# A change to a kernel

A Trainium2 kernel in raw Bass. Each change is traced through the code before it is run; then its result is given, and at the end why.

## The inputs

From the reference program:

~~~python
kernel_name = 'mk_prb_d4_jaxref_r8_b40d29'
~~~

The reference program's inputs, by name, type and shape:

~~~text
L0_attn_x: float32 [16, 256, 128]
L0_attn_Wq: float32 [128, 128]
L0_attn_bq: float32 [128]
L0_attn_Wk: float32 [128, 128]
L0_attn_bk: float32 [128]
L0_attn_Wv: float32 [128, 128]
L0_attn_bv: float32 [128]
L0_attn_Wo: float32 [128, 128]
L0_attn_bo: float32 [128]
L0_ffn_weight: float32 [128, 128]
L0_ffn_alpha: float32 [1]
L0_ffn_bias: float32 [128]
L1_attn_norm_scale: float32 [128]
L1_attn_wq: float32 [128, 16, 64]
L1_attn_wk: float32 [128, 16, 64]
L1_attn_wv: float32 [128, 16, 64]
L1_attn_w_out: float32 [16, 64, 128]
L1_attn_b_out: float32 [128]
L1_ffn_gate_w: float32 [128, 8]
L1_ffn_gate_b: float32 [8]
L1_ffn_w1: float32 [8, 128, 512]
L1_ffn_w3: float32 [8, 128, 512]
L1_ffn_w2: float32 [8, 512, 128]
L2_attn_w_qkv: float32 [384, 128]
L2_attn_w_out: float32 [128, 128]
L2_ffn_Wr: float32 [128, 8]
L2_ffn_br: float32 [8]
L2_ffn_ln_g: float32 [128]
L2_ffn_ln_b: float32 [128]
L2_ffn_W1: float32 [8, 128, 512]
L2_ffn_b1: float32 [8, 512]
L2_ffn_W2: float32 [8, 512, 128]
L2_ffn_b2: float32 [8, 128]
L3_attn_W_kv_down: float32 [128, 128]
L3_attn_W_k_up: float32 [128, 128]
L3_attn_W_v_up: float32 [128, 128]
L3_attn_W_q: float32 [128, 128]
L3_attn_W_q_rope: float32 [128, 32]
L3_attn_W_k_rope: float32 [128, 32]
L3_attn_W_o: float32 [128, 128]
L3_ffn_gate_w: float32 [128, 8]
L3_ffn_gate_b: float32 [8]
L3_ffn_w1: float32 [8, 128, 512]
L3_ffn_b1: float32 [8, 512]
L3_ffn_w2: float32 [8, 512, 128]
L3_ffn_b2: float32 [8, 128]
L3_ffn_ws1: float32 [128, 512]
L3_ffn_bs1: float32 [512]
L3_ffn_ws2: float32 [512, 128]
L3_ffn_bs2: float32 [128]
~~~

## The kernel

This version passes the check below. Parts that the changes do not touch are left out, as marked.

~~~python
from contextlib import ExitStack
import numpy as np
import concourse.bass as bass
from concourse import mybir
ALU = mybir.AluOpType
ACT = mybir.ActivationFunctionType
AX = mybir.AxisListType
F32 = mybir.dt.float32
BF16 = mybir.dt.bfloat16
HALF = mybir.dt.float16
I32 = mybir.dt.int32
P = 128
SEQ = 256
CHUNK = 512
TILES = CHUNK // P
TOKENS = 16 * SEQ
ALL = TOKENS // P
NCH = TOKENS // CHUNK
# ... lines 19 to 47 left out
class Event:
    def __init__(self, sem, per):
        self.sem, self.per, self.base, total = sem, per, {}, 0
        for stage, steps in STAGES.items():
# ... lines 52 to 55 left out
    def wait(self, eng, stage, i, k=0):
        assert 0 <= k < self.per[stage], (stage, k)
        eng.wait_ge(self.sem, self.value(stage, i, k))
class Chain:
    def __init__(self, eng, event, stage, i):
        self.eng, self.event, self.stage, self.i, self.k = eng, event, stage, i, 0
    def link(self, ins):
        ins.then_inc(self.event.sem, 1)
        self.event.wait(self.eng, self.stage, self.i, self.k)
# ... lines 65 to 68 left out
    def settle(self):
        self.event.wait(self.eng, self.stage, self.i, self.k - 1)
# ... lines 71 to 87 left out
def build_program(nc, A, out):
    ctx = ExitStack()
    with ctx:
# ... lines 91 to 106 left out
        ident = sb("ident", [P, P])
        ident16 = sb("ident16", [P, P], BF16)
        mask16 = sb("mask16", [P, P], BF16)
        before = sb("before", [P, P])
# ... lines 111 to 125 left out
        w2t = sb("w2t", [P, 4, P])
# ... lines 127 to 139 left out
        w3o = region[:, 512:640]
# ... lines 141 to 213 left out
        o_tok, oT2 = tmp[:, 1, :], tmp[:, 0, :]
        ahead = {}
        for layer, free in ((2, wm), (3, wm2)):
# ... lines 217 to 221 left out
        acc = bank("acc")
# ... lines 223 to 226 left out
        misc = bank("misc")
# ... lines 228 to 257 left out
        proj_full = event("proj_full", L0=4, A1=8, A2=3, A3=8)
# ... lines 259 to 282 left out
        oT_made = event("oT_made", A1=8, A2=1, A3=1)
        moved = event("moved", A2=1, A3=4)
        sel_full = event("sel_full", A2=8, A3=8)
        stacked = event("stacked", A2=8, A3=8)
        masked = event("masked", A2=4, A3=4)
        o_scaled = event("o_scaled", A2=2, A3=2)
        o_turned = event("o_turned", A2=1, A3=1)
# ... lines 290 to 293 left out
        acc_full = event("acc_full", L0=1, A=1)
        yT_made = event("yT_made", L0=1, A1=1)
        y_turned = event("y_turned", L0=1, A1=1)
        x_made = event("x_made", L0=1, A=1, C=1)
# ... lines 298 to 312 left out
        def stage_closed(eng, stage):
            for engine_done in done.values():
                eng.wait_ge(engine_done, ORDER.index(stage) + 1)
        def parity_tiles(layer, b):
            return sum((SLOT_TILES[l] + 1 - b) // 2 for l in TOP if l < layer)
        def results_sent(eng, layer, b, tiles):
            count = tiles * 32 + 32 * parity_tiles(layer, b)
            if not (isinstance(count, int) and count == 0):
                eng.wait_ge(y_sent[b], count)
# ... lines 322 to 327 left out
        DOWN = {1: 2, 2: 1, 3: 2}
        def unit1(u):
            return u // 4, (u // 2) % 2, u % 2
        def last_chunk_apart(eng, chunk):
# ... lines 332 to 337 stand in the diff
        CONSTS = [(ident[:, :], "ident"), (mask32, "causal"), (head_sum, "head_sum"),
                  (head_pick[:, :], "head_pick"), (pick32[:, :, :], "expert_pick"), (rank_w[:, :], "rank_w"),
                  (cos_t[:, :], "cos_t"), (sin_t[:, :], "sin_t"), (before[:, :], "before"),
                  (before_e[:, :, :], "before_e"), (multiples[:, :], "multiples"), (tile_no[:, :], "tile_no"),
# ... lines 342 to 345 left out
        def _(sp):
# ... lines 347 to 353 left out
            x_src = A["L0_attn_x"].rearrange("b s d -> (b s) d").rearrange("(c t p) d -> c p t d", p=P, t=TILES)
            load(x[:, 0:TILES, :], x_src[0], x_in)
# ... lines 356 to 374 left out
            for c in range(1, NCH):
                load(x[:, TILES * c:TILES * (c + 1), :], x_src[c], x_in)
# ... lines 377 to 391 left out
            def feed_experts(layer):
                sp.wait_ge(rows_sent[layer], 16 * ALL * TOP[layer])
                stage_closed(sp, f"A{layer}")
                def step(s, half, b, first):
                    if not first:
                        xg_turned.wait(sp, f"M{layer}", s - 2)
                        dest_f_made.wait(sp, f"M{layer}", s - 2, 1)
                    sp.dma_start(xg_b[b], slot_rows[layer][bass.ds(s * SLOTS, SLOTS), :]
                                 .rearrange("(t p) c -> p t c", p=P)).then_inc(xg_in[b], 16)
                slot_tiles(sp, layer, step)
            def feed_combine(layer):
# ... lines 403 to 405 left out
                def step(c, half, b, first):
                    if not first:
                        x_made.wait(sp, f"C{layer}", c - 2)
                    for j in range(TOP[layer]):
                        sp.dma_start(qT[:, 2 * b + j, :].rearrange("p (t d) -> p t d", t=TILES),
                                     results[layer][bass.ds(c * CHUNK + TOKENS * j, CHUNK), :]
# ... lines 412 to 418 left out
            for dst, name in ((w3d, "W_kv_down"), (w3k, "W_k_up"), (w3v, "W_v_up"), (w3q, "W_q"), (w3o, "W_o"),
# ... lines 420 to 433 left out
            y_dst = out.rearrange("b s d -> (b s) d").rearrange("(c t p) d -> c p t d", p=P, t=TILES)
            for c in range(NCH):
                x_made.wait(sp, "C3", c)
                sp.dma_start(y_dst[c], x[:, TILES * c:TILES * (c + 1), :]).then_inc(y_out, 16)
            sp.wait_ge(y_out, 16 * NCH)
        @block.gpsimd
        def _(pool):
            pool.memset(pow_half[:, :], -0.5).then_inc(setup_g, 1)
            pool.wait_ge(setup_g, 1)
            def norms(layer):
# ... lines 444 to 450 left out
                ln_stats.wait(pool, before_stage, NCH - 1, 8)
                link(pool.tensor_scalar(rstd[:, 0, :], mv[:, :, 1], LN_EPS, None, ALU.add))
# ... lines 453 to 508 left out
        def _(act):
            def copy(dst, src):
                return act.activation(dst, src, ACT.Copy)
# ... lines 512 to 514 left out
            copy(cols[:, :], misc[:, 0:ROWS]).then_inc(setup_a, 1)
            act.wait_ge(setup_pe, 2)
            copy(tsum[:, 1:2], misc[:, 0:1]).then_inc(setup_a, 1)
            act.wait_ge(setup_pe, 3)
            copy(w2t[:, :, :], mo[0][:, :].rearrange("p (n i) -> p n i", n=4)).then_inc(setup_a, 1)
            act.wait_ge(setup_pe, 4)
            copy(w0f, misc[:, 0:P]).then_inc(setup_a, 1)
            act.wait_ge(setup_a, 5)
            def split(layer):
                act.wait_ge(exp_in[layer], 16 * len(split_from(layer)))
                for src, n in split_from(layer):
                    copy(experts[layer][:, 0, n, :], src).then_inc(hi_made, 1)
# ... lines 527 to 534 left out
            def finish(stage, i):
                acc_full.wait(act, stage, i, 0)
# ... lines 537 to 550 left out
            def turn_prob(stage, i, u):
# ... lines 552 to 554 left out
                copy(p16[u % 4][:, 0, :], pts[u % 2][:, :]).then_inc(probT_high.sem, 1)
# ... lines 556 to 572 left out
            copy(w1[:, 0, :], region[:, :]).then_inc(w1_high, 1)
            def router(layer):
                stage = f"R{layer}"
                def turned_chunk(i, first):
                    xn_turned.wait(act, stage, i)
                    if not first:
                        lg_full.wait(act, stage, i - 1)
                    copy(xnT[:, :], pt[:, :]).then_inc(xT_made.sem, 1)
                turned_chunk(0, True)
                with act.Fori(0, NCH - 1) as i:
# ... lines 583 to 591 left out
            def experts_act(layer):
                stage = f"M{layer}"
                last = SLOT_TILES[layer] - 1
                def turned_rows(s, b):
# ... lines 596 to 601 left out
                    else:
                        ins = copy(xb[:, b, 0, :], src)
                    ins.then_inc(xh_made.sem, 1)
                def hidden_high(s, h):
                    gated.wait(act, stage, s, 2 * h + 1)
                    copy(hb[:, h, 0, :], hids[0][:, h, :]).then_inc(hh_made.sem, 1)
                def keep_y(s, b):
                    down_done.wait(act, stage, s, 1)
                    copy(y_sb[:, b, :, :], (ob, misc)[b][:, 0:2 * P].rearrange("p (t d) -> p t d", t=2))\
# ... lines 611 to 613 left out
                def step(s, half, b, first):
                    end = isinstance(s, int) and s == last
                    start = isinstance(s, int) and s == 0
                    if layer > 1:
                        e = act.value_load(tile_ei[0:1, bass.ds(s, 1)], min_val=0, max_val=E - 1)
                    for h in range(2):
# ... lines 620 to 624 left out
                        else:
                            if not first:
                                hl_made.wait(act, stage, s - 2, h)
                            for f in range(2):
                                at = (ROW_B1_2 if layer == 2 else ROW_B1_3) + 2 * h + f
                                ins = act.activation(hids[b][:, h, SLOTS * f:SLOTS * (f + 1)],
                                                     sco[h][:, SLOTS * f:SLOTS * (f + 1)],
                                                     ACT.Relu if layer == 2 else ACT.Gelu,
                                                     bias=cols[:, bass.ds(e * FB + at, 1)])
                        ins.then_inc(act_made.sem, 1)
                        if h == 0:
                            if not (start or (isinstance(s, int) and s == 1)):
                                y_sent_before(act, b, half)
                                keep_y(s - 2, b)
                            if layer == 1 and not start:
                                if not first:
# ... lines 641 to 654 left out
                def y_sent_before(eng, b, half):
                    results_sent(eng, layer, b, half - 1)
# ... lines 657 to 665 left out
            def attention(layer):
                stage = f"A{layer}"
                def stack(i, n):
# ... lines 669 to 672 left out
                    copy(k_stack[:, g, :] if kind else q_raw, (acc if n == 0 else misc)[:, :]).then_inc(stacked.sem, 1)
# ... lines 674 to 676 left out
                def prepare(i, s):
                    if s == (21 if layer == 2 else 19):
                        xn_turned.wait(act, stage, i)
                        copy(ahead[layer]["xT"], acc[:, :]).then_inc(xT_made.sem, 1)
                    if layer == 2:
                        if s == 23:
                            high(i, 0, 0, misc, SCALE2)
                            high(i, 2, 1, acc, 1.0)
# ... lines 685 to 688 left out
                    else:
                        if s == 21:
                            proj_full.wait(act, stage, i, 0)
                            copy(cT3, acc[:, :]).then_inc(proj_read_a.sem, 1)
                        if s == 22:
                            high(i, 0, 1, misc, SCALE3)
                        if s == 25:
                            high(i, 2, 4, acc, 1.0)
                        if s == 30:
# ... lines 698 to 704 stand in the diff
                            prob_turned.wait(act, stage, i, s - 3)
                        g, b, j = unit2(s)
                        for qt in range(2):
                            lo, hi = 128 * qt, 128 + 256 * qt
                            ins = act.activation(prob[:, s % 3, lo:hi], scos[s % 3][:, lo:hi], ACT.Exp,
# ... lines 710 to 718 stand in the diff
                    if layer == 3:
                        for s in range(FB):
                            sh_up.wait(act, stage, i, s)
                            if s >= 2:
# ... lines 723 to 733 stand in the diff
            vb = [sco[0], sco[1], pt, ob]
            def q_evac(i, j):
                q_full.wait(act, "A1", i, j)
                act.activation(q16[:, j % 2, 0, :], misc[:, :], ACT.Copy, scale=SCALE1).then_inc(q_high.sem, 1)
            def k_evac(i, j):
                k_full.wait(act, "A1", i, j)
                copy(k16[:, j % 2, 0, :], misc[:, :]).then_inc(k_high.sem, 1)
# ... lines 741 to 747 left out
            def keep_values(i):
                for n in range(8):
                    proj_full.wait(act, "A1", i, n)
                    copy(v16[:, n // 2, 0, 512 * (n % 2):512 * (n % 2) + 512], vb[n % 4][:, :])\
                        .then_inc(proj_read_a.sem, 1)
            def chunk(i, more):
                for s in range(UNITS + 5):
                    if s >= 8 and s % 4 == 0:
                        j = (s - 8) // 4
                        av_full.wait(act, "A1", i, 4 * j + 3)
                        if j >= 2:
                            out_done.wait(act, "A1", i, j - 2)
                        copy(o16[:, j % 2, 0, :], ob[:, :]).then_inc(oT_high.sem, 1)
                    if s < UNITS:
                        if s % 4 == 0 and s // 4 + 1 < 8:
                            q_evac(i, s // 4 + 1)
                        if s % 4 == 2 and s // 4 + 1 < 8:
                            k_evac(i, s // 4 + 1)
                        exps("A1", i, s)
                    if 2 <= s < UNITS + 2:
                        turn_prob("A1", i, s - 2)
                    if more:
                        prepare(i + 1, s)
                finish("A1", i)
                if more:
                    keep_values(i + 1)
# ... lines 774 to 776 left out
            last_chunk_apart(act, chunk)
# ... lines 778 to 795 left out
        def _(pe):
            def mm(dst, lhsT, rhs, start, stop):
                return pe.matmul(dst, lhsT, rhs, start=start, stop=stop)
            def mm3(dst, left, right, start, stop):
                mm(dst, left(0), right(0), start, False)
                mm(dst, left(1), right(0), False, False)
                return mm(dst, left(0), right(1), False, stop)
            pe.wait_ge(const_in, 16 * N_CONST)
            pe.transpose(misc[:, 0:ROWS], rows[:, :], ident[0:ROWS, 0:ROWS]).then_inc(setup_pe, 1)
            pe.wait_ge(setup_a, 2)
            pe.wait_ge(setup_v, 1)
            mm(misc[:, 0:1], ones[:, :], tsum[:, 0:1], True, True).then_inc(setup_pe, 1)
            pe.wait_ge(att_in[0], 16 * N_ATT[0])
            for n in range(4):
                ins = pe.transpose(mo[0][:, n * P:(n + 1) * P], w2raw[:, n, :], ident[:, :])
            ins.then_inc(setup_pe, 1)
            pe.wait_ge(setup_v, 6)
            pe.transpose(misc[:, 0:P], tern[:, 2, :], ident[:, :]).then_inc(setup_pe, 1)
            pe.wait_ge(setup_a, 5)
            def turn_x(stage, i, dst=misc):
                xn_made.wait(pe, stage, i, 3)
                for t in range(TILES):
                    ins = pe.transpose(dst[:, t * P:(t + 1) * P], xn[:, t, :], ident[:, :])
                ins.then_inc(xn_turned.sem, 1)
            def finish(stage, i):
                yT_made.wait(pe, stage, i, 0)
                for t in range(TILES):
                    ins = pe.transpose(misc[:, t * P:(t + 1) * P], yT[:, t * P:(t + 1) * P], ident[:, :])
                ins.then_inc(y_turned.sem, 1)
            def router(layer):
                stage = f"R{layer}"
                stage_closed(pe, ORDER[ORDER.index(stage) - 1])
                def turn_chunk(i, first):
                    xn_made.wait(pe, stage, i, 7)
                    if not first:
                        xT_made.wait(pe, stage, i - 1)
                    for t in range(TILES):
                        ins = pe.transpose(pt[:, t * P:(t + 1) * P], xn[:, t, :], ident[:, :])
                    ins.then_inc(xn_turned.sem, 1)
                def logits(i):
                    xT_made.wait(pe, stage, i)
                    for t in range(TILES):
                        ins = mm(misc[:, bass.ds(i * (TILES * E) + t * E, E)], xnT[:, t * P:(t + 1) * P],
# ... lines 839 to 841 left out
                with pe.Fori(0, NCH - 1) as i:
                    turn_chunk(i + 1, False)
                    logits(i)
                logits(NCH - 1)
# ... lines 846 to 849 left out
                mm(misc[:, 0:ALL * E], before[:, :], chosen, True, True)
                mm(misc[:, ALL * E:2 * ALL * E], ones[:, :], chosen, True, True).then_inc(ranks_full.sem, 1)
                pe.sem_inc(done["pe"], 1)
                stage_closed(pe, f"T{layer}")
            def experts_pe(layer):
# ... lines 855 to 858 left out
                def expert(s):
                    return pe.value_load(tile_ei[0:1, bass.ds(s, 1)], min_val=0, max_val=E - 1)
                def turn_rows(s, b, half, start):
# ... lines 862 to 864 left out
                    for t in range(2):
                        ins = pe.transpose(pt[:, SLOTS * b + P * t:SLOTS * b + P * (t + 1)], xg_b[b][:, t, 0:P],
                                           ident[:, :])
                    ins.then_inc(xg_turned.sem, 1)
                def up(s, b, h, e, start):
                    if h == 0:
                        xl_made.wait(pe, stage, s, xl_last)
                    for n, bank_, full in ((0, sco[h], up_full), (1, mo[h], gate_full))[:2 if layer == 1 else 1]:
# ... lines 873 to 877 left out
                        for f in range(2):
                            at = (2 * h + f) * P
                            ins = mm3(bank_[:, SLOTS * f:SLOTS * (f + 1)],
                                      lambda hl: w[:, hl, n, bass.ds(e * (FB * P) + at, P)],
                                      lambda hl: xb[:, b, hl, :], True, True)
                        ins.then_inc(full.sem, 1)
                def down(s, b, h, e, start):
# ... lines 885 to 888 left out
                    for t in range(2):
                        y = dst[:, P * t:P * (t + 1)]
                        if h == 0 and layer > 1:
                            for hl in range(2):
                                mm(y, pick16[:, bass.ds(e * P, P)], b2[:, layer - 2, hl, :], t == 0 and hl == 0, False)
                        for f in range(2):
                            at = (2 * h + f) * P
                            ins = mm3(y, lambda hl: hb[:, h, hl, SLOTS * f + P * t:SLOTS * f + P * (t + 1)],
                                      lambda hl: w[:, hl, DOWN[layer], bass.ds(e * (FB * P) + at, P)],
# ... lines 898 to 902 left out
                def step(s, half, b, e_before, e, load_next):
                    end = isinstance(s, int) and s == last
                    start = isinstance(s, int) and s == 0
                    e_next = None
                    for h in range(2):
# ... lines 908 to 910 left out
                        if not start:
                            down(s - 1, 1 - b, h, e_before, isinstance(s, int) and s <= 2)
# ... lines 913 to 915 left out
                def run(s, half, count):
                    e_before, e = None if isinstance(s, int) and s == 0 else expert(s - 1), expert(s)
# ... lines 918 to 922 left out
                with pe.Fori(0, (last - 6) // 4) as i:
# ... lines 924 to 928 left out
            def turn_prob(stage, i, u):
# ... lines 930 to 932 left out
                for kt in range(2):
                    for qt in range(2):
# ... lines 935 to 940 left out
                        ins = mm(pts[u % 2][:, dst:dst + P], prob[:, u % 3, src:src + P], scale_d[:, u % 2, qt, :],
                                 True, True)
                ins.then_inc(prob_turned.sem, 1)
            def attention(layer):
# ... lines 945 to 951 left out
                def project(dst, w, src):
                    mm(dst[:, :], w, src, True, True).then_inc(proj_full.sem, 1)
                def values(dst, src, w):
                    for t in range(TILES):
                        ins = mm(dst[:, t * P:(t + 1) * P], src[:, t * P:(t + 1) * P], w, True, True)
# ... lines 957 to 959 left out
                def select(i, n):
                    g, kind = n // 2, n % 2
                    dst = acc if n == 0 else misc
                    if n >= 2:
                        stacked.wait(pe, stage, i, n - 1)
                    mm(dst[:, :], pick_rows[:, 2 * kind, g, :, :].rearrange("p r c -> p (r c)"),
                       parts[:, 2 * kind, :], True, False)
                    mm(dst[:, :], pick_rows[:, 2 * kind + 1, g, :, :].rearrange("p r c -> p (r c)"),
                       parts[:, 2 * kind + 1, :], False, True).then_inc(sel_full.sem, 1)
                def prepare(i, s):
                    if s == (20 if layer == 2 else 18):
                        if not isinstance(i, int):
                            x_made.wait(pe, stage, i - 2)
                        turn_x(stage, i, acc)
                    if layer == 2:
                        if s == 22:
                            xT_made.wait(pe, stage, i)
                            if not isinstance(i, int):
                                stacked.wait(pe, stage, i - 1, 7)
                            project(misc, w2t[:, 0, :], xT)
                            project(acc, w2t[:, 1, :], xT)
                        if s == 25:
                            proj_read_v.wait(pe, stage, i, 0)
                            values(misc, xT, w2t[:, 2, :])
                            proj_read_v.wait(pe, stage, i, 1)
                            select(i, 0)
                        if s == 27:
                            proj_read_v.wait(pe, stage, i, 2)
                            select(i, 1)
                    else:
                        if s == 20:
                            xT_made.wait(pe, stage, i)
                            project(acc, w3d, xT)
                        if s == 21:
                            if not isinstance(i, int):
                                stacked.wait(pe, stage, i - 1, 7)
                            project(misc, w3q, xT)
                        if s == 22:
                            proj_read_a.wait(pe, stage, i, 0)
                            rope(acc, 0, xT)
                        if s == 24:
                            proj_read_v.wait(pe, stage, i, 0)
                            rope(misc, 1, xT)
                            proj_read_v.wait(pe, stage, i, 1)
                            project(acc, w3k, cT3)
# ... lines 1005 to 1007 left out
                        if s == 27:
                            proj_read_v.wait(pe, stage, i, 6)
                            rope(acc, 3, cT3)
# ... lines 1011 to 1019 left out
                def scores(i, u):
# ... lines 1021 to 1026 left out
                    for qt in range(2):
                        dst = scos[u % 3][:, 128 * qt:128 + 256 * qt]
                        q0, w = SEQ * b + 128 * qt, 128 + 128 * qt
                        mm(dst, q_stack[:, g % 2, j, q0:q0 + P], k_stack[:, g, SEQ * b:SEQ * b + w], True, False)
                        if layer == 3:
                            mm(dst, turned_q[:, q0:q0 + P], turned_k[:, SEQ * b:SEQ * b + w], False, False)
                        ins = mm(scos[u % 3][:, 256 * qt:256 * qt + 128], ident16[:, :], mask16[:, :], False, True)
                    ins.then_inc(s_full.sem, 1)
                def turn(i, u):
# ... lines 1036 to 1038 left out
                    for at in (0, 128, 256):
                        ins = pe.transpose(pts[u % 2][:, at:at + P], prob[:, u % 3, at:at + P], ident[:, :])
                    ins.then_inc(prob_turned.sem, 1)
                def average(i, u):
                    g, b, j = unit2(u)
                    c = 8 * (4 * g + j)
                    probT_made.wait(pe, stage, i, u)
                    for qt in range(2):
                        dst = ob[:, P * (2 * b + qt) + c:P * (2 * b + qt) + c + 8]
                        for kt in range(qt + 1):
# ... lines 1049 to 1062 stand in the diff
                        if 2 <= s < UNITS + 2:
                            turn(i, s - 2)
                        if s >= 3:
                            average(i, s - 3)
                    if more:
                        stacked.wait(pe, stage, i + 1, 1)
                    if layer == 3:
                        for t in range(TILES):
                            mm(acc[:, P * t:P * (t + 1)], ones[0:1, :], bs2_row, t == 0, False)
                        exp_made.wait(pe, stage, i, UNITS - 1)
                        for s in range(FB + 1):
                            if s < FB:
                                if s >= 2:
                                    sh_act.wait(pe, stage, i, s - 2)
                                mm(sco[s % 2][:, :], ws1[:, s * P:(s + 1) * P], xnT[:, :], True, True)\
                                    .then_inc(sh_up.sem, 1)
                            if s >= 1:
                                sh_act.wait(pe, stage, i, s - 1)
                                for t in range(TILES):
# ... lines 1082 to 1099 stand in the diff
                for n, dst in enumerate((sco[0], sco[1], pt)):
                    mm(dst[:, :], w0[:, n, :], xnT[:, :], True, True).then_inc(proj_full.sem, 1)
                mm(acc[:, :], w0f, xnT[:, :], True, False)
                proj_read_a.wait(pe, "L0", i, 3)
                mm(ob[:, :], head_sum, qT[:, 1, :], True, True).then_inc(proj_full.sem, 1)
                proj_read_v.wait(pe, "L0", i, 1)
                mm(acc[:, :], w0[:, 3, :], oT[:, 0, :], False, True).then_inc(acc_full.sem, 1)
# ... lines 1107 to 1140 left out
            def av(i, u):
                j, h, b = unit1(u)
                if u % 4 == 0 and j:
                    oT_made.wait(pe, "A1", i, j - 1)
# ... lines 1145 to 1151 left out
            def out_proj(i, j):
                oT_made.wait(pe, "A1", i, j)
                mm3(acc[:, :], w1_block(W1O, j), lambda hl: o16[:, j % 2, hl, :], j == 0, j == 7)\
                    .then_inc((acc_full if j == 7 else out_done).sem, 1)
            def prepare(i, s):
                if s == 30:
                    if not isinstance(i, int):
# ... lines 1159 to 1165 left out
            def chunk(i, more):
                proj_read_v.wait(pe, "A1", i, 7)
                for s in range(UNITS + 6):
                    if s < UNITS:
                        if s % 4 == 0 and s // 4 + 1 < 8:
                            q_proj(i, s // 4 + 1)
                        if s % 4 == 2 and s // 4 + 1 < 8:
                            k_proj(i, s // 4 + 1)
                        scores(i, s)
                    if more:
                        prepare(i + 1, s)
                    if 2 <= s < UNITS + 2:
                        turn_prob("A1", i, s - 2)
                    if 4 <= s < UNITS + 4:
                        av(i, s - 4)
                    if s >= 9 and s % 4 == 1:
                        out_proj(i, (s - 9) // 4)
                if more:
                    for n in range(4):
                        values(i + 1, n)
                    k_made.wait(pe, "A1", i + 1, 0)
                finish("A1", i)
                if more:
                    for n in range(4, 8):
                        values(i + 1, n)
# ... lines 1191 to 1194 left out
            last_chunk_apart(pe, chunk)
# ... lines 1196 to 1209 left out
        def _(dve):
# ... lines 1211 to 1222 left out
            dve.tensor_tensor(bias0[:, :], cols[:, COL["L0_attn_bo"]:COL["L0_attn_bo"] + 1],
                              cols[:, COL["L0_ffn_bias"]:COL["L0_ffn_bias"] + 1], ALU.add).then_inc(setup_v, 1)
            dve.tensor_copy(ident16[:, :], ident[:, :]).then_inc(setup_v, 1)
# ... lines 1226 to 1238 left out
            def measure(stage, i):
# ... lines 1240 to 1249 left out
                dve.tensor_copy(mv[:, bass.ds(i * TILES, TILES), :], mv4).then_inc(ln_stats.sem, 1)
# ... lines 1251 to 1261 left out
            def finish(stage, i):
                y_turned.wait(dve, stage, i, 0)
                dst = x[:, bass.ds(i * TILES, TILES), :]
                dve.tensor_tensor(dst, dst, misc[:, :].rearrange("p (t d) -> p t d", t=TILES), ALU.add)\
                    .then_inc(x_made.sem, 1)
# ... lines 1267 to 1276 left out
            def router(layer):
# ... lines 1278 to 1289 left out
                lg_full.wait(dve, stage, NCH - 1)
                dve.tensor_tensor(lg[:, 0, :, :], misc[:, 0:ALL * E].rearrange("p (t e) -> p t e", t=ALL),
                                  across(rb[:, layer - 1, :]), ALU.add).then_inc(lg_made.sem, 1)
                lg_made.wait(dve, f"T{layer}", 0)
                xn_made.wait(dve, stage, NCH - 1, 7)
# ... lines 1295 to 1360 left out
            def experts_dve(layer):
# ... lines 1362 to 1377 left out
                def gate(s, h, hid=hids[0]):
# ... lines 1379 to 1381 left out
                    dve.scalar_tensor_tensor(out=hid[:, h, :], in0=hids[1][:, h, :], scalar=1.0, in1=sco[h][:, :],
                                             op0=ALU.add, op1=ALU.mult).then_inc(gated.sem, 1)
# ... lines 1384 to 1386 left out
                def place(s, b):
# ... lines 1388 to 1391 left out
                    dve.tensor_tensor(f, f, xg_b[b][:, :, ID_COL], ALU.add).then_inc(dest_f_made.sem, 1)
# ... lines 1393 to 1430 left out
            def combine(layer):
                stage = f"C{layer}"
                stage_closed(dve, f"M{layer}")
                before_layer = {1: 0, 2: TOP[1], 3: TOP[1] + TOP[2]}[layer] * NCH // 2 * 16
                def step(c, half, b, first):
                    dve.wait_ge(yc_in[b], half * (16 * TOP[layer]) + (16 * TOP[layer] + before_layer))
                    for j in range(TOP[layer]):
                        for t in range(TILES):
                            tile = c * TILES + t
                            xt = x[:, bass.ds(tile, 1), :].rearrange("p a d -> p (a d)")
                            last = dve.scalar_tensor_tensor(out=xt, in0=qT[:, 2 * b + j, t * P:(t + 1) * P],
                                                            scalar=gate_w[:, j, bass.ds(tile, 1)], in1=xt,
                                                            op0=ALU.mult, op1=ALU.add)
# ... lines 1444 to 1446 left out
                    last.then_inc(x_made.sem, 1)
                    if layer < 3:
                        x_made.wait(dve, stage, c)
# ... lines 1450 to 1462 left out
            def row_scale(stage, i, u):
# ... lines 1464 to 1468 left out
                for qt in range(2):
                    ins = dve.tensor_scalar(scale_d[:, u % 2, qt, :], ident[:, :], rrow[:, u % 4, qt:qt + 1],
                                            None, ALU.mult)
                ins.then_inc(scale_made.sem, 1)
            def attention(layer):
# ... lines 1474 to 1491 left out
                def rotated_parts(i, first, dst, low_rows):
                    proj_read_v.wait(dve, stage, i, first - 1)
                    take(dve.tensor_tensor(rotated, rot[:, 0, :], rot[:, 1, :], ALU.add))
                    proj_read_v.wait(dve, stage, i, first)
                    take(dve.tensor_copy(dst, rotated))
                    proj_read_v.wait(dve, stage, i, first + 1)
# ... lines 1498 to 1507 left out
                def prepare(i, s):
                    if s == (19 if layer == 2 else 17):
                        normalise(stage, i, to_xn, 1, 0)
                    if layer == 2:
                        if s == 24:
                            low(i, 0, misc, scale)
                            low(i, 2, acc, 1.0)
# ... lines 1515 to 1518 left out
                    else:
                        if s == 23:
                            low(i, 0, misc, scale)
                            times(i, 0, acc, 2, scale)
# ... lines 1523 to 1525 left out
                        if s == 26:
                            low(i, 2, acc, 1.0)
                        if s == 27:
                            times(i, 0, misc, 5, 1.0)
                        if s == 28:
                            times(i, 1, acc, 6, 1.0)
# ... lines 1532 to 1536 left out
                def advance(i):
# ... lines 1538 to 1541 left out
                        dve.tensor_copy(turned_q, after["q"]).then_inc(moved.sem, 1)
                        dve.tensor_copy(turned_k, after["k"]).then_inc(moved.sem, 1)
                    dve.tensor_copy(v2, after["v"].rearrange("p (t d) -> p t d", t=TILES)).then_inc(moved.sem, 1)
                def keep_turned(i, u):
                    prob_turned.wait(dve, stage, i, u)
# ... lines 1547 to 1559 stand in the diff
                    exp_made.wait(dve, stage, i, UNITS - 1)
                    dve.reciprocal(rsum, sums).then_inc(o_scaled.sem, 1)
                    o_scaled.wait(dve, stage, i, 0)
                    av_full.wait(dve, stage, i, UNITS - 1)
                    dve.tensor_tensor(o_tok.rearrange("p (h c) -> p h c", c=8), ob[:, :].rearrange("p (h c) -> p h c", c=8),
                                      rsum.rearrange("p t (h o) -> p (t h) o", o=1)
                                      .broadcast_to([P, TILES * HEADS, 8]), ALU.mult).then_inc(o_scaled.sem, 1)
                    if more:
# ... lines 1568 to 1581 stand in the diff
            dve.wait_ge(rstd_made, 1)
            with dve.Fori(0, NCH) as i:
                normalise("L0", i, to_xn, 1, 0)
                proj_read_a.wait(dve, "L0", i, 1)
                dve.tensor_tensor(qT[:, 0, :], oT[:, 0, :], yT, ALU.add).then_inc(proj_read_v.sem, 1)
# ... lines 1587 to 1589 left out
                x_made.wait(dve, "L0", i)
# ... lines 1591 to 1623 left out
            def chunk(i, more):
                for s in range(UNITS + 5):
                    if s >= 8 and s % 4 == 0:
                        j = (s - 8) // 4
                        oT_high.wait(dve, "A1", i, j)
                        dve.tensor_tensor(o16[:, j % 2, 1, :], ob[:, :], o16[:, j % 2, 0, :], ALU.subtract)\
                            .then_inc(oT_made.sem, 1)
                    if s < UNITS:
                        if s % 4 == 1 and s // 4 + 1 < 8:
                            q_low(i, s // 4 + 1)
                        if s % 4 == 3 and s // 4 + 1 < 8:
                            k_low(i, s // 4 + 1)
                        row_max("A1", i, s)
                    if 1 <= s <= UNITS:
                        row_scale("A1", i, s - 1)
                    if 3 <= s < UNITS + 3:
                        u = s - 3
                        probT_high.wait(dve, "A1", i, u)
                        dve.tensor_tensor(p16[u % 4][:, 1, :], pts[u % 2][:, :], p16[u % 4][:, 0, :], ALU.subtract)\
                            .then_inc(probT_made.sem, 1)
                    if more:
                        prepare(i + 1, s)
                if more:
                    for n in range(4):
                        values_low(i + 1, n)
                finish("A1", i)
                if more:
                    for n in range(4, 8):
                        values_low(i + 1, n)
# ... lines 1653 to 1656 left out
            last_chunk_apart(dve, chunk)
            x_made.wait(dve, "A1", NCH - 1)
# ... lines 1659 to 1664 left out
            x_made.wait(dve, "A2", NCH - 1)
# ... lines 1666 to 1671 left out
            x_made.wait(dve, "A3", NCH - 1)
# ... lines 1673 to 1683 left out
def constants():
# ... lines 1685 to 1691 left out
    return {
        "ident": np.eye(P, dtype=f32),
# ... lines 1694 to 1697 left out
        "rank_w": np.broadcast_to(np.arange(E, 0, -1, dtype=f32), (P, E)).copy(),
        "before": np.triu(np.ones((P, P), f32), 1),
        "before_e": np.broadcast_to(np.tril(np.ones((E, E), f32), -1), (P, E, E)).copy(),
        "multiples": np.broadcast_to(np.arange(0, TOKENS, SLOTS, dtype=f32), (P, TOKENS // SLOTS)).copy(),
# ... lines 1702 to 1724 left out
~~~

## The check

Each version is built for the chip and then run in the instruction-level simulator with its race detector on. The run must end, and the outputs must be finite and agree with the reference within bounds. A version can fail by a data race, a semaphore race, a deadlock, NaN or inf, wrong values, a read of memory that it has not written, or a refusal by the build. The simulator fills memory that was never written with NaN and refuses most reads of bytes that still belong to an earlier tile. The race detector takes semaphore waits and drains, with what follows from them, as order. Queue order serves between TensorE's matmuls and transposes, except in the row-tile case below; on another engine it does not order a compute instruction's write after an earlier compute instruction's read, whatever the distance. It also counts as data races, when nothing orders them, two engines on one PSUM bank and 32-partition quadrant, reads included; two matmuls from different row tiles of one tiling mode into one bank and quadrant; and two Pool instructions in which different Q7 cores both read or both write the same 16 partitions, the cores being counted from each operand's start partition. A wait on an engine's compute instruction covers its earlier compute instructions. Most reads of SBUF or PSUM bytes last written under another tensor's name are refused, padding included.

## Change 1, to the kernel above

~~~diff
--- before.py
+++ after.py
@@ -332,6 +332,11 @@
             with eng.Fori(0, NCH - 1) as i:
                 chunk(i, True)
             chunk(NCH - 1, False)
+        def ends_apart(eng, chunk):
+            chunk(0, True, True)
+            with eng.Fori(0, NCH - 2) as i:
+                chunk(i + 1, False, True)
+            chunk(NCH - 1, False, False)
         AHEAD = 17
         def unit2(u):
             return u // 8, (u // 4) % 2, u % 4
@@ -698,7 +703,10 @@
                             stack(i, 0)
                         if s == 31:
                             stack(i, 1)
-                def chunk(i, more):
+                def keep_output(i):
+                    o_turned.wait(act, stage, i)
+                    copy(oT2, misc[:, :]).then_inc(oT_made.sem, 1)
+                def chunk(i, first, more):
                     for s in range(UNITS):
                         nmax_made.wait(act, stage, i, s)
                         if s >= 3:
@@ -710,9 +718,11 @@
                                                  bias=nmax[:, s % 4, qt:qt + 1],
                                                  accum_out=sums[:, 2 * b + qt, 4 * g + j:4 * g + j + 1])
                         ins.then_inc(exp_made.sem, 1)
-                        if s % 8 == 1 and g < 3:
+                        if s == 0 and not first:
+                            keep_output(i - 1)
+                        if s % 8 == 2 and g < 3:
                             stack(i, 2 * g + 2)
-                        if s % 8 == 4 and g < 3:
+                        if s % 8 == 5 and g < 3:
                             stack(i, 2 * g + 3)
                         if more:
                             prepare(i + 1, s)
@@ -723,11 +733,10 @@
                                 sh_down.wait(act, stage, i, s - 2)
                             act.activation(shared_h[:, s % 2, :], sco[s % 2][:, :], ACT.Gelu,
                                            bias=cols[:, ROW_BS1 + s:ROW_BS1 + s + 1]).then_inc(sh_act.sem, 1)
-                    o_turned.wait(act, stage, i)
-                    copy(oT2, misc[:, :]).then_inc(oT_made.sem, 1)
                 for s in range(AHEAD, UNITS):
                     prepare(0, s)
-                last_chunk_apart(act, chunk)
+                ends_apart(act, chunk)
+                keep_output(NCH - 1)
             stage_closed(act, "L0")
             router(1)
             act.wait_ge(blank_sent, 16 * 4 * len(TOP))
@@ -1049,14 +1058,29 @@
                             ins = mm(dst, probT[:, u % 2, (256 if kt else P * qt):(256 if kt else P * qt) + P],
                                      v2[:, 2 * b + kt, c:c + 8], kt == 0, kt == qt)
                     ins.then_inc(av_full.sem, 1)
-                def chunk(i, more):
+                def turn_output(i):
+                    o_scaled.wait(pe, stage, i, 1)
+                    for t in range(TILES):
+                        ins = pe.transpose(misc[:, t * P:(t + 1) * P], o_tok[:, t * P:(t + 1) * P], ident[:, :])
+                    ins.then_inc(o_turned.sem, 1)
+                def project_output(i):
+                    oT_made.wait(pe, stage, i)
+                    for t in range(TILES):
+                        ins = mm(acc[:, P * t:P * (t + 1)], oT2[:, P * t:P * (t + 1)], w2t[:, 3, :] if layer == 2 else w3o,
+                                 layer == 2 and t == 0, t == TILES - 1)
+                    ins.then_inc(acc_full.sem, 1)
+                def chunk(i, first, more):
                     moved.wait(pe, stage, i, moved.per[stage] - 1)
                     for s in range(UNITS + 3):
                         if s < UNITS:
                             scores(i, s)
-                            if s % 8 == 0 and s // 8 < 3:
+                            if s == 0 and not first:
+                                turn_output(i - 1)
+                            if s == 1 and not first:
+                                project_output(i - 1)
+                            if s % 8 == 1 and s // 8 < 3:
                                 select(i, 2 * (s // 8) + 2)
-                            if s % 8 == 3 and s // 8 < 3:
+                            if s % 8 == 4 and s // 8 < 3:
                                 select(i, 2 * (s // 8) + 3)
                             if more:
                                 prepare(i + 1, s)
@@ -1082,18 +1106,11 @@
                                     ins = mm(acc[:, P * t:P * (t + 1)], shared_h[:, (s - 1) % 2, P * t:P * (t + 1)],
                                              ws2[:, s - 1, :], False, False)
                                 ins.then_inc(sh_down.sem, 1)
-                    o_scaled.wait(pe, stage, i, 1)
-                    for t in range(TILES):
-                        ins = pe.transpose(misc[:, t * P:(t + 1) * P], o_tok[:, t * P:(t + 1) * P], ident[:, :])
-                    ins.then_inc(o_turned.sem, 1)
-                    oT_made.wait(pe, stage, i)
-                    for t in range(TILES):
-                        ins = mm(acc[:, P * t:P * (t + 1)], oT2[:, P * t:P * (t + 1)], w2t[:, 3, :] if layer == 2 else w3o,
-                                 layer == 2 and t == 0, t == TILES - 1)
-                    ins.then_inc(acc_full.sem, 1)
                 for s in range(AHEAD, UNITS):
                     prepare(0, s)
-                last_chunk_apart(pe, chunk)
+                ends_apart(pe, chunk)
+                turn_output(NCH - 1)
+                project_output(NCH - 1)
             with pe.Fori(0, NCH) as i:
                 turn_x("L0", i)
                 xT_made.wait(pe, "L0", i, 0)
@@ -1547,13 +1564,20 @@
                     if u >= 2:
                         av_full.wait(dve, stage, i, u - 2)
                     dve.tensor_copy(probT[:, u % 2, 0:384], pts[u % 2][:, 0:384]).then_inc(probT_made.sem, 1)
-                def chunk(i, more):
+                def add_output(i):
+                    acc_full.wait(dve, stage, i)
+                    dst = x[:, bass.ds(i * TILES, TILES), :]
+                    dve.tensor_tensor(dst, dst, acc[:, :].rearrange("p (t d) -> p t d", t=TILES), ALU.add)\
+                        .then_inc(x_made.sem, 1)
+                def chunk(i, first, more):
                     for s in range(UNITS + 2):
                         if s < UNITS:
                             row_max(stage, i, s)
+                        if s == 2 and not first:
+                            add_output(i - 1)
                         if s >= 2:
                             keep_turned(i, s - 2)
-                        if s % 8 == 2 and s // 8 < 3:
+                        if s % 8 == 3 and s // 8 < 3:
                             mask(i, s // 8 + 1)
                         if more and s < UNITS:
                             prepare(i + 1, s)
@@ -1568,14 +1592,11 @@
                         if layer == 3:
                             sh_up.wait(dve, stage, i, FB - 1)
                         advance(i + 1)
-                    acc_full.wait(dve, stage, i)
-                    dst = x[:, bass.ds(i * TILES, TILES), :]
-                    dve.tensor_tensor(dst, dst, acc[:, :].rearrange("p (t d) -> p t d", t=TILES), ALU.add)\
-                        .then_inc(x_made.sem, 1)
                 for s in range(AHEAD, UNITS):
                     prepare(0, s)
                 advance(0)
-                last_chunk_apart(dve, chunk)
+                ends_apart(dve, chunk)
+                add_output(NCH - 1)
             dve.wait_ge(x_in, 16 * NCH)
             with dve.Fori(0, NCH) as i:
                 measure("N0", i)
~~~

### Trace

1. Hunks in order.
   - `ends_apart`: chunk 0 is peeled with the Python integer 0, `Fori(0, NCH - 2)` runs `chunk(i + 1, False, True)`, and the last chunk is separate.
   - ACT: `keep_output(i)` (reads `misc`, writes `oT2`, increments `oT_made`) moves from the end of chunk i to s == 0 of chunk i+1. Stacks move from s%8 == 1, 4 to 2, 5.
   - PE: `turn_output` (writes `misc`) runs at s == 0 and `project_output` (writes `acc`) at s == 1 of the next chunk. Selects move from s%8 == 0, 3 to 1, 4.
   - DVE: `add_output` (reads `acc`, updates `x`, increments `x_made`) runs at s == 2 of the next chunk. `mask` moves from s%8 == 2 to 3.
   - Each engine has a tail for chunk NCH-1. NCH = 4096/512 = 8, so the loop has 6 trips over chunks 1 to 6.

2. Does the deferred handshake close into a cycle? In chunk 1, PE issues `scores(1,0)` and then `turn_output(0)`, which waits for `o_scaled` (0,1). DVE issues that instruction at the end of chunk 0, before its own `row_max(1,0)`. ACT does `exps` 0 and then `keep_output(0)`, which waits for `o_turned`. PE does `scores(1,1)`, then `project_output(0)`, which waits for `oT_made`. DVE does `row_max` 0, 1, 2 and then `add_output(0)`, which waits for `acc_full`. PE reaches that increment at s == 1 and goes on to `scores(1,2)`. No cycle appears in the printed lines.

3. Is `misc` free at `turn_output(i-1)`? The last users are `select(i,1)` and its copy. PE ran `stacked.wait(pe, stage, i + 1, 1)` at the end of the earlier chunk, so they are finished. `select(i,2)` at s == 1 writes `misc` after `project_output` waited for `oT_made`, which is the ACT read of `misc`. Closed.

4. Does anything write `acc` between the shared-expert sums of layer 3 and the deferred projection, which has start False there? Between them PE issues `scores(i,0)`, `turn_output` into `misc`, and `scores(i,1)`; `select(i,0)` into `acc` ran in the earlier chunk's `prepare`. The partial sum survives. `acc` is next written by `turn_x(stage, i, acc)`, at s == 20 in layer 2 and s == 18 in layer 3. In the loop its argument is i+2, and `x_made.wait(pe, stage, i - 2)` becomes a wait on chunk i, whose `add_output` ran at s == 2. In the last chunk, `mm(acc..., bs2_row...)` follows `average`, whose `probT_made` comes from `keep_turned(i,0)`, issued by DVE after `add_output`. Closed.

5. Buffers that the removed end-of-chunk waits protected:
   - `sums`: ACT's chunk i+1 `exps` waits for `nmax_made`, a later DVE instruction than the `reciprocal` that reads `sums`.
   - `ob`: `average(i+1,0)` waits for `probT_made`, also later on DVE than the read of `ob`.
   - `o_tok`, `rsum`: DVE rewrites them at the end of chunk i+1, after `acc_full` of chunk i, which follows the transposes that read `o_tok`. The `rsum` read by the `o_tok` instruction precedes those transposes through `o_scaled`.
   - `oT2`: `keep_output(i)` waits for `o_turned` of i, a PE instruction later than `project_output(i-1)`.

   All of these are ordered.

6. What does peeling do to `prepare`? Its guards read `if not isinstance(i, int):`. Formerly chunk 0 ran inside `Fori(0, NCH - 1)`, so `prepare(i + 1, s)` had a register value and took the waits, even for chunk 1. Now `chunk(0, True, True)` calls `prepare(1, s)` with the integer 1, and each such guard is skipped. Two concern PE: `x_made.wait(pe, stage, i - 2)` and `stacked.wait(pe, stage, i - 1, 7)`. For i = 1 the first would name chunk -1, so nothing in this stage is lost. The second would name `stacked` (0,7), which is a real event.

7. Is `stacked` (0,7) needed in layer 2? PE at s == 22 does `xT_made.wait(pe, stage, i)` for 1, then `project(misc, w2t[:, 0, :], xT)`. ACT at s == 21 has g = 21//8 = 2, and `s % 8 == 5` gives `stack(0, 7)`. After it comes `prepare(1, 21)`, which issues the `xT_made` copy. The wait on that copy covers the earlier ACT instruction, so layer 2 stays ordered without the skipped wait.

8. And in layer 3? ACT makes `xT` at s == 19, before `stack(0,7)` at s == 21. PE at s == 20 has 20%8 == 4, so `select(0, 7)` writes `misc`; `prepare(1, 20)` then waits for `xT_made` and projects into `acc`. At s == 21 PE issues `scores(0, 21)`. Neither select condition holds (21%8 == 5), and `prepare(1, 21)` goes straight to `project(misc, w3q, xT)`, because 1 is an integer.
   ACT's reader is `copy(k_stack[:, g, :] if kind else q_raw, (acc if n == 0 else misc)[:, :])` with n = 7, so it reads `misc` into `k_stack[:, 3, :]`.

9. Could an unprinted wait cover this? The opening lines of `scores` are left out. ACT reaches `stack(0,7)` only after the activations of unit 21, which wait for `nmax_made` (0,21). That comes from DVE's `row_max` on those scores. A wait for stack 7 placed ahead of the unit-21 score matmuls would therefore hang, so a completing run cannot have one there. Between `scores(0,21)` and the projection, every PE line of the path is printed, and no wait stands there. `turn(0,19)` and `average(0,18)` come after `prepare` in the same trip.
   The DVE route does not help either: `mask(0,3)` at s == 19 precedes stack 7 on ACT.

10. What happens: ACT's stack follows scores 21 by way of DVE, while PE can start the projection directly behind those scores. Nothing orders the copy of selected keys before PE overwrites `misc`. The Trainium skill's PSUM page says a TensorE write and a ScalarE read of one bank and quadrant at once is a collision, and asks for a semaphore guard by bank. The copy may well pick up query projections in place of group 3's keys, but the missing order is itself the failure under the detector.

11. Do the other chunks suffer? In the loop, `prepare(i + 2, 21)` has a register, and PE waits for `stacked` (i+1,7). ACT needs `scores` 21 and `prob_turned` 18; PE issued the turn of 18 at s == 20 and `scores` 21 before the wait. This neither hangs nor races. The fault is limited to chunk 0 of layer 3.

12. Weighing: the moved output path is well ordered, and layer 2 is saved by the `xT_made` copy being issued after stack 7. Layer 3's chunk 0 loses its only guard between ACT's read of `misc` and PE's `project(misc, w3q, xT)`, on every schedule. Wrong values would be the consequence, but the race detector should meet the unordered pair first. The forecast is a data race on the `misc` bank in A3.

Verdict before the run: it fails with a data race (chance of passing: 4 in 100).

### Result

The version failed with a data race.

~~~text
PsumBankConflict: PSUM bank conflict (core 0): Activation READ(misc) and the earlier PE WRITE(misc) both use PSUM bank 7, partitions 0-31, and nothing orders them: the earlier instruction is PE instruction #11273 and engine Activation is only synchronized with PE instructions through #11272.
Prior Instruction I-12730 :  PE Matmult out=[dt.float32@misc_set:[[512, 128], [1, 512]]] in=[dt.float32@wm2_set:[[8192, 128], [1, 512]], dt.float32@region_set+384:[[4096, 128], [1, 128]]] start_tensor_calc=True stop_tensor_calc=True tile_size=(128, 128) tile_position=(0, 0)  update:S[proj_full]++1
Current Instruction I-3451 : ACT Activation wait:S[sel_full]>=72 out=[dt.float16@kT_set+1536:[[2048, 128], [1, 512]]] in=[dt.float32@misc_set:[[512, 128], [1, 512]], 0, 1, 0] func=ActivationFunctionType.Copy  update:S[stacked]++1
~~~

## Trying a fix

Step 8 found it: the Activation READ is layer 3's `stack(0, 7)`, waiting for `sel_full` at 64 + 8 = 72; the PE WRITE at `region_set+384` is `project(misc, w3q, xT)` of `prepare(1, 21)`. Both integer guards should skip only chunk 0, so the layer 2 twin is mended too.

~~~diff
--- before.py
+++ after.py
@@ -984,5 +984,5 @@
                         if s == 22:
                             xT_made.wait(pe, stage, i)
-                            if not isinstance(i, int):
+                            if not (isinstance(i, int) and i == 0):
                                 stacked.wait(pe, stage, i - 1, 7)
                             project(misc, w2t[:, 0, :], xT)
@@ -1001,5 +1001,5 @@
                             project(acc, w3d, xT)
                         if s == 21:
-                            if not isinstance(i, int):
+                            if not (isinstance(i, int) and i == 0):
                                 stacked.wait(pe, stage, i - 1, 7)
                             project(misc, w3q, xT)
~~~

PE now waits for `stacked` (0,7) before projecting chunk 1 into `misc`. ACT can reach that copy: scores 21 and the turn of unit 18 are already issued, so no cycle forms, and no increment count changes. The prologue still skips the wait. The remaining risk is a similar integer guard in a left-out line of some `prepare`, or a left-out alias of `tmp` that the deferred output meets. Passing is the likelier outcome. Chance of passing: 82 in 100.

The patched version passed the check.

The run confirms that restoring the wait on `stacked` (0,7) clears the report; the patched version was not run on a chip. The patch cures the fault and keeps the deferred output. PE gives up starting that projection before ACT's copy. The layer 2 hunk was not tested alone and, by step 7, adds no needed order. Tying `region_set+384` to `w3q` rests on a left-out line. No other printed guard needs mending.

## Why change 1 failed

The deciding rule is the check's: two engines on one PSUM bank and quadrant must be ordered. The Trainium skill's PSUM page agrees: guard by bank and quadrant. In the passing kernel chunk 0 ran inside `Fori`, so the index was a register and the wait was emitted. A chip could be harmed, by a collision or by keys overwritten with query projections, where the timing lets the two accesses meet (not run).

The trace in hindsight. The forecast was right, and for the real cause. Step 6 decided it by noticing that peeling chunk 0 turns the index of `prepare` into an integer. Steps 8 to 10 carried it to the exact pair, and those deciding steps hold.

Step 9 inferred, past the left-out opening of `scores`, that no wait for stack 7 could stand there; the message settles that no order existed. Step 7's claim that layer 2 stays ordered agrees with the report naming layer 3 after all the A2 selects. The patched version passed, so no second fault showed.

To carry over. When a loop's first trip is peeled with a Python integer, check every `isinstance(i, int)` guard reached with i + 1 as well: a wait meant to be skipped only for chunk 0 may vanish for chunk 1, whose predecessor is real.
